# A change to a kernel

A Trainium2 kernel in raw Bass. Each change is traced through the code before it is run; then its result is given, and at the end why.

## The inputs

The reference program's inputs, by name, type and shape:

~~~text
L0_attn_x: float32 [4, 1024, 128]
L0_attn_Wq: float32 [128, 128]
L0_attn_bq: float32 [128]
L0_attn_Wk: float32 [128, 128]
L0_attn_bk: float32 [128]
L0_attn_Wv: float32 [128, 128]
L0_attn_bv: float32 [128]
L0_attn_Wo: float32 [128, 128]
L0_attn_bo: float32 [128]
L0_ffn_centroids: float32 [8, 128]
L0_ffn_ln_g: float32 [8, 128]
L0_ffn_ln_b: float32 [8, 128]
L0_ffn_W1: float32 [8, 128, 512]
L0_ffn_b1: float32 [8, 512]
L0_ffn_W2: float32 [8, 512, 128]
L0_ffn_b2: float32 [8, 128]
L1_attn_Wq: float32 [128, 1024]
L1_attn_Wk: float32 [128, 1024]
L1_attn_Wv: float32 [128, 1024]
L1_attn_Wproj: float32 [1024, 128]
L1_attn_q_rms_w: float32 [64]
L1_attn_k_rms_w: float32 [64]
L1_attn_omega: float32 [16]
L1_attn_u: float32 [16, 64]
L1_ffn_w1_w: float32 [512, 128]
L1_ffn_w1_s: float32 [512]
L1_ffn_w2_w: float32 [512, 128]
L1_ffn_w2_s: float32 [512]
L1_ffn_h1_w: float32 [512, 512]
L1_ffn_h1_s: float32 [512]
L1_ffn_h2_w: float32 [512, 512]
L1_ffn_h2_s: float32 [512]
L1_ffn_w3_w: float32 [128, 512]
L1_ffn_w3_s: float32 [128]
~~~

## The kernel

This version passes the check below. Parts that the changes do not touch are left out, as marked.

~~~python
from contextlib import ExitStack
from itertools import chain
import numpy as np
import concourse.bass as bass
from concourse import mybir
from concourse.alu_op_type import AluOpType as ALU
ACT = mybir.ActivationFunctionType
AX = mybir.AxisListType
F32 = mybir.dt.float32
F32R = mybir.dt.float32r
BF16 = mybir.dt.bfloat16
P = 128
BANK = 512
CHUNK = 512
TILES = CHUNK // P
EPS = 1e-5
POS = 64
# ... lines 18 to 20 left out
class Lane:
    def __init__(self, nc, engine, name, per):
        self.sem, self.engine, self.per, self.base, self.n = nc.alloc_semaphore(name), engine, per, per, 0
        if per:
            engine.sem_inc(self.sem, per)
    def begin(self, it):
        self.base, self.n = it * self.per + self.per, 0
    def did(self, instruction, k=1):
        instruction.then_inc(self.sem, k)
        self.n += k
        return self.n
    def need(self, engine, number):
        if not (isinstance(self.base, int) and self.base + number == 0):
            engine.wait_ge(self.sem, self.base + number)
def settle(*lanes):
    found, said = [x.n for x in lanes], [x.per for x in lanes]
    assert found == said, (found, said)
def interleave(main, side, n_main, n_side):
    given, left = 0.0, 0
    for n, _ in enumerate(main):
        given += n_side / n_main
        while left < given and next(side, "end") != "end":
            left += 1
        if left < given:
            left = given
    for _ in side:
        pass
def barrier(nc):
    nc.all_engine_barrier()
def sbuf(nc, ctx, name, shape, dt=F32):
    return ctx.enter_context(nc.sbuf_tensor(name, shape, dt))
def attention(nc, ps, const, tag, qh, ql, kh, kl, extra, v_of, y_of, groups, heads, seq):
    NB = 4
# ... lines 54 to 62 left out
    RING = 3
# ... lines 64 to 67 left out
    with ExitStack() as ctx:
        QA = [sbuf(nc, ctx, f"{tag}QA{b}", [P, heads, W], F32R) for b in range(NB)]
        KA = [sbuf(nc, ctx, f"{tag}KA{b}", [P, heads, W], F32R) for b in range(NB)]
        QB = [sbuf(nc, ctx, f"{tag}QB{b}", [P, heads, W], F32R) for b in range(NB)] if two else None
        KB = [sbuf(nc, ctx, f"{tag}KB{b}", [P, heads, W], F32R) for b in range(NB)] if two else None
        V = [sbuf(nc, ctx, f"{tag}V{b}", [P, IT, P]) for b in range(NB)]
# ... lines 74 to 77 left out
        spare = sbuf(nc, ctx, f"{tag}spare", [P, RING])
# ... lines 79 to 88 left out
        O = ps[:, 6, :]
        D = ps[:, 7, :]
        ld = [nc.alloc_semaphore(f"{tag}_loaded{b}") for b in range(NB)]
        s1_full = nc.alloc_semaphore(f"{tag}_s1_full")
        s1_free = nc.alloc_semaphore(f"{tag}_s1_free")
        mx_done = nc.alloc_semaphore(f"{tag}_mx_done")
        t_full = nc.alloc_semaphore(f"{tag}_t_full")
        neg_full = nc.alloc_semaphore(f"{tag}_neg_full")
        row_full = [nc.alloc_semaphore(f"{tag}_row_full{b}") for b in range(NB)]
        s2_full = nc.alloc_semaphore(f"{tag}_s2_full")
        p_full = nc.alloc_semaphore(f"{tag}_p_full")
        p_free = nc.alloc_semaphore(f"{tag}_p_free")
        s2_masked = nc.alloc_semaphore(f"{tag}_s2_masked")
        summed = nc.alloc_semaphore(f"{tag}_summed")
        d_copied = nc.alloc_semaphore(f"{tag}_d_copied")
        d_turned = nc.alloc_semaphore(f"{tag}_d_turned")
        r_full = nc.alloc_semaphore(f"{tag}_r_full")
        rb_full = nc.alloc_semaphore(f"{tag}_rb_full")
# ... lines 107 to 113 stand in the diff
        nc.vector.sem_inc(o_done, 1)
        DA = HC if two else 0
        if two:
            nc.gpsimd.sem_inc(summed, R)
            nc.tensor.sem_inc(d_turned, HC)
        for c in range(HC):
            nc.vector.sem_inc(stored[c], 16)
        def load(g, b, first=True, second=True):
            parts = []
            if first:
                parts += [(QA, r, s) for r, s in qh] + [(KA, r, s) for r, s in kh]
                if two:
                    parts += [(QB, r, s) for r, s in ql] + [(KB, r, s) for r, s in kl]
            if second:
                parts += [(KA if k else QA, r, s) for k, r, s in extra]
            for buf, (r0, r1), src in parts:
                nc.sync.dma_start(buf[b][r0:r1, :, :].bitcast(F32), src(g)).then_inc(ld[b], 16)
            if first:
                nc.sync.dma_start(V[b][:, :, :], v_of(g)).then_inc(ld[b], 16)
# ... lines 133 to 161 left out
            nc.tensor.transpose(S1[0][0:heads * IT, 0:P], mx[:, b % 2, :, :].rearrange("p h t -> p (h t)"), const["ident"][:, :]).then_inc(t_full, 1)
# ... lines 163 to 253 left out
                last = nc.tensor.matmul(D[:, t * P:(t + 1) * P], lhs, const["ident"][:, :], start=True, stop=True)
# ... lines 255 to 303 left out
        def step(g, r, b, r1, r2, more, most):
            b1, b2 = (b + 1) % NB, (b + 2) % NB
            ahead = Maxima(g + 2, r2, b2, most, more)
            block(g, r, b, 1, (g, b, 0), ahead, 0, 2 / 3 if more else 1)
            if more:
                block(g + 1, r1, b1, 0, (g, b, 1), ahead, 2 / 3, 1)
        def load_when_free(g, b):
# ... lines 311 to 334 stand in the diff
        ahead = Maxima(1, 0, 1)
        ahead.give(RING / CH)
        block(0, 0, 0, 0, None, ahead, RING / CH, 1)
# ... lines 338 to 346 left out
        for part in range(3):
            finish(groups - 1, NB - 1, 1, part)
        for c in range(HC):
            nc.sync.wait_ge(stored[c], 16 * (groups + 1))
        barrier(nc)
def layernorm(nc, V, A, x, out, stats, mv, rstd, eps, spare, after):
    V.need(nc.vector, after)
    for t in range(TILES):
        V.did(nc.vector.bn_stats(stats[:, t, :], x[:, t, :]))
    V.need(nc.vector, V.n)
# ... lines 357 to 371 stand in the diff
    n = T.did(last)
    T.need(nc.scalar, n)
# ... lines 374 to 437 stand in the diff
    PAIRS = HD // P
    with ExitStack() as ctx:
        wo = sbuf(nc, ctx, "mwo", [P, KC, P])
        bo = sbuf(nc, ctx, "mbo", [P, P])
        cent = sbuf(nc, ctx, "mcent", [P, experts])
        gT, bT = sbuf(nc, ctx, "mg", [P, experts]), sbuf(nc, ctx, "mb", [P, experts])
        w1 = sbuf(nc, ctx, "mw1", [P, experts, hidden])
        b1 = sbuf(nc, ctx, "mb1", [P, experts, FC])
        w2 = sbuf(nc, ctx, "mw2", [P, experts, FC, P])
        b2 = sbuf(nc, ctx, "mb2", [experts, P])
        wq, wk, wv = (sbuf(nc, ctx, f"m{n}", [P, HD]) for n in ("wq", "wk", "wv"))
        wqn, wkn = sbuf(nc, ctx, "mwqn", [P, 1]), sbuf(nc, ctx, "mwkn", [P, 1])
        u, kw = sbuf(nc, ctx, "mu", [heads, dim]), sbuf(nc, ctx, "mkw", [heads, dim])
        usq, us = sbuf(nc, ctx, "musq", [heads, dim]), sbuf(nc, ctx, "mus", [heads, 1])
        G = sbuf(nc, ctx, "mG", [P, heads])
        om, om1, slopes = (sbuf(nc, ctx, f"m{n}", [P, heads]) for n in ("om", "om1", "slopes"))
        iota = sbuf(nc, ctx, "miota", [P, TILES, experts])
        eps, spare = sbuf(nc, ctx, "meps", [P, 1]), sbuf(nc, ctx, "mspare", [P, 1])
# ... lines 456 to 462 stand in the diff
        top = sbuf(nc, ctx, "mtop", [P, TILES])
        eq, oh, ohn = (sbuf(nc, ctx, f"m{n}", [P, TILES, experts]) for n in ("eq", "oh", "ohn"))
        ohT = sbuf(nc, ctx, "mohT", [experts, CHUNK])
        h = sbuf(nc, ctx, "mh", [P, 2, FC, CHUNK])
        sq = sbuf(nc, ctx, "msq", [P, HD])
        ss = sbuf(nc, ctx, "mss", [P, 2 * heads])
        qk = sbuf(nc, ctx, "mqk", [P, 2, HD])
        v = sbuf(nc, ctx, "mval", [P, HD])
        high, low = sbuf(nc, ctx, "mhi", [P, 2, PAIRS, P], F32R), sbuf(nc, ctx, "mlo", [P, 2, PAIRS, P], F32R)
        z, zabs, g, gj = (sbuf(nc, ctx, f"m{n}", [P, TILES, heads]) for n in ("z", "zabs", "slope", "gj"))
# ... lines 473 to 531 stand in the diff
        nc.sync.sem_inc(out_g, 16)
        nc.sync.sem_inc(out_v, 16)
        nc.sync.sem_inc(out_qk, 64)
        def tiled(view):
            return view.rearrange("p (t d) -> p t d", d=P)
        def load(c, T, V, A):
            at = bass.ds(c * CHUNK, CHUNK)
            for lane in (T, V, A):
                lane.need(nc.sync, lane.n)
            nc.sync.dma_start(y[:, :, :], scr["y0"][:, at].rearrange("(k p) n -> p k n", p=P)).then_inc(c_in, 16)
            nc.sync.dma_start(x[:, :, :], ins["x"][at, :].rearrange("(t p) d -> p t d", p=P)).then_inc(c_in, 16)
        def before(c, T, V, A):
            V.need(nc.tensor, V.n)
            A.need(nc.tensor, A.n)
            nc.tensor.wait_ge(c_in, c * 32 + 32)
            nc.vector.wait_ge(c_in, c * 32 + 32)
            for t in range(TILES):
                for k in range(KC):
                    last = nc.tensor.matmul(ps[:, 4, t * P:(t + 1) * P], y[:, k, t * P:(t + 1) * P], wo[:, k, :],
                                            start=k == 0, stop=k == KC - 1)
                if t < TILES - 1:
                    yield
            pr = T.did(last)
            T.need(nc.vector, pr)
# ... lines 556 to 566 stand in the diff
                last = nc.tensor.matmul(ps[:, 6, t * experts:(t + 1) * experts], x1T[:, t * P:(t + 1) * P], cent[:, :],
                                        start=True, stop=True)
            lg = T.did(last)
# ... lines 570 to 598 left out
        def moe(T, V, A):
# ... lines 600 to 607 left out
            for e in range(experts + 1):
# ... lines 609 to 622 left out
                if e:
# ... lines 624 to 635 left out
                    for t in range(TILES):
                        acc_at = V.did(nc.vector.scalar_tensor_tensor(acc[:, t, :], ps[:, 2, t * P:(t + 1) * P], oh[:, t, d:d + 1],
                                                                      acc[:, t, :], ALU.mult, ALU.add))
                    yield
        def handover(T, V, A):
# ... lines 641 to 658 stand in the diff
            nc.sync.dma_start(jpos[:, :], ins["jpos"][bass.ds(c, 1), :, :].rearrange("a p t -> (a p) t")).then_inc(j_in, 16)
            V.need(nc.tensor, V.n)
            A.need(nc.tensor, A.n)
            for t in range(TILES):
                last = nc.tensor.matmul(ps[:, 7, t * heads:(t + 1) * heads], xT[:, t * P:(t + 1) * P], G[:, :], start=True, stop=True)
            gm = T.did(last)
# ... lines 665 to 671 stand in the diff
                    lane, n = out_at[k - 2]
                    lane.need(nc.tensor, n)
                bank = 3 + k % 2 * 2
                pair = ps[:, bank:bank + 2, :].rearrange("p a n -> p (a n)")
                for m in range(2):
                    last = nc.tensor.matmul(ps[:, bank + m, :], xT[:, t * P:(t + 1) * P], (wq, wk, wv)[kind][:, m * BANK:(m + 1) * BANK],
# ... lines 678 to 680 left out
                if kind == 2:
                    nc.scalar.wait_ge(out_v, c * 16 * TILES + (t + 1) * 16)
                    vc = A.did(nc.scalar.activation(v[:, :], pair, ACT.Copy))
                    A.need(nc.sync, vc)
                    nc.sync.dma_start(scr["v1"][at, :][t * P:(t + 1) * P, :], v[:, :]).then_inc(out_v, 16)
                    out_at[k] = A, vc
# ... lines 687 to 699 stand in the diff
                V.need(nc.vector, rc)
                to = qk[:, kind, :].rearrange("p (h d) -> p h d", d=dim)
                out_at[k] = V, V.did(nc.vector.tensor_tensor(to, pair.rearrange("p (h d) -> p h d", d=dim),
# ... lines 703 to 707 left out
            def transpose(k, half):
# ... lines 709 to 731 left out
                if kind == 1 and half == 1:
                    V.need(nc.sync, evac[-1])
                    for n, name in enumerate(("q1", "k1")):
                        for part, buf in enumerate((high, low)):
                            nc.sync.dma_start(scr[name][part, :, at][:, t * P:(t + 1) * P].rearrange("(k p) i -> p k i", p=P),
# ... lines 737 to 757 stand in the diff
            V.need(nc.vector, V.n)
            nc.vector.wait_ge(j_in, c * 16 + 16)
            V.did(nc.vector.tensor_tensor(gj[:, :, :], g[:, :, :], jpos[:, :].unsqueeze(2).to_broadcast([P, TILES, heads]), ALU.mult))
# ... lines 761 to 763 left out
            V.did(nc.vector.tensor_tensor(aug[:, :, 1, :], g[:, :, :], aug[:, :, 0, :].bitcast(F32), ALU.subtract))
            V.need(nc.vector, V.n)
            ag = V.did(nc.vector.tensor_tensor(aug[:, :, 3, :], gj[:, :, :], aug[:, :, 2, :].bitcast(F32), ALU.subtract))
# ... lines 767 to 797 stand in the diff
            for lane in (T, V, A):
                lane.begin(it - 1)
            for e in (nc.sync, nc.tensor, nc.vector, nc.scalar):
# ... lines 801 to 813 stand in the diff
        nc.sync.wait_ge(out_qk, 64 * (steps * TILES + 1))
        barrier(nc)
def final(nc, ps, const, ins, scr, result, tokens, hidden, kc):
    PER = {"T": 19, "V": 36, "A": 15}
    FC = hidden // P
    with ExitStack() as ctx:
        wp = sbuf(nc, ctx, "fwp", [P, kc, P])
        w1, w2 = sbuf(nc, ctx, "fw1", [P, hidden]), sbuf(nc, ctx, "fw2", [P, hidden])
        h1, h2 = sbuf(nc, ctx, "fh1", [P, FC, hidden]), sbuf(nc, ctx, "fh2", [P, FC, hidden])
        w3, s3 = sbuf(nc, ctx, "fw3", [P, FC, P]), sbuf(nc, ctx, "fs3", [P, P])
        sc = sbuf(nc, ctx, "fsc", [P, 4, FC])
        eps, spare = sbuf(nc, ctx, "feps", [P, 1]), sbuf(nc, ctx, "fspare", [P, 1])
        y, x = sbuf(nc, ctx, "fy", [P, kc, CHUNK]), sbuf(nc, ctx, "fx", [P, TILES, P])
        r, x3n, x3, x3l, res = (sbuf(nc, ctx, f"f{n}", [P, TILES, P]) for n in ("r", "x3n", "x3", "x3l", "res"))
# ... lines 828 to 843 stand in the diff
        def tiled(view):
            return view.rearrange("p (t d) -> p t d", d=P)
        def load(c, T, V, A):
            at = bass.ds(c * CHUNK, CHUNK)
            for lane in (T, V, A):
                lane.need(nc.sync, lane.n)
            nc.sync.dma_start(y[:, :, :], scr["y1"][:, at].rearrange("(k p) n -> p k n", p=P)).then_inc(c_in, 16)
            nc.sync.dma_start(x[:, :, :], scr["x2"][at, :].rearrange("(t p) d -> p t d", p=P)).then_inc(c_in, 16)
        def before(c, T, V, A):
            V.need(nc.tensor, V.n)
            A.need(nc.tensor, A.n)
            nc.tensor.wait_ge(c_in, c * 32 + 32)
            nc.vector.wait_ge(c_in, c * 32 + 32)
            for t in range(TILES):
                for k in range(kc):
                    last = nc.tensor.matmul(ps[:, 6, t * P:(t + 1) * P], y[:, k, t * P:(t + 1) * P], wp[:, k, :],
                                            start=k == 0, stop=k == kc - 1)
                if t < TILES - 1:
                    yield
# ... lines 863 to 869 stand in the diff
            turn(nc, T, A, x3n, ps[:, 7, :], xTn, ident)
            yield
# ... lines 872 to 908 left out
        def handover(T, V, A):
            for lane in (A, T, V):
                lane.need(nc.vector, lane.n)
            V.did(nc.vector.tensor_copy(x3l[:, :, :], x3[:, :, :]))
            V.need(nc.vector, V.n)
            V.did(nc.vector.tensor_copy(x3[:, :, :], x3n[:, :, :]))
            V.did(nc.vector.tensor_copy(xT[:, :], xTn[:, :]))
        def after(c, T, V, A):
            V.need(nc.tensor, V.n)
            A.need(nc.tensor, A.n)
            for t in range(TILES):
                for k in range(FC):
                    last = nc.tensor.matmul(ps[:, 5, t * P:(t + 1) * P], hd[:, k, t * P:(t + 1) * P], w3[:, k, :], start=k == 0, stop=k == FC - 1)
                if t % 2 and t < TILES - 1:
                    yield
            pr = T.did(last)
            yield
            T.need(nc.vector, pr)
            V.need(nc.vector, V.n)
            V.did(nc.vector.tensor_tensor(r[:, :, :], tiled(ps[:, 5, :]), s3[:, :].unsqueeze(1).to_broadcast([P, TILES, P]), ALU.mult))
# ... lines 929 to 935 stand in the diff
        def step(c, T, V, A, last_post, next_pre):
            if next_pre:
                load(c + 1, T, V, A)
# ... lines 939 to 952 stand in the diff
        T, V, A = lanes("l", PER["T"], PER["V"], PER["A"])
        with nc.Fori(1, steps - 1) as it:
# ... lines 955 to 963 left out
        final_lanes = lanes("e", 0, 0, 0)
        step(steps - 1, *final_lanes, True, False)
        for _ in after(steps - 1, *final_lanes):
            pass
        nc.sync.wait_ge(out, 16 * (steps + 1))
def build(nc, ins, result, B, S, upto=5):
    tokens = B * S
    H0, H1, DIM1 = 16, 16, 64
    D0 = P // H0
    ps = nc.alloc_psum_tensor("ps", [P, 8, BANK], F32)
    def scratch(name, shape):
        return nc.dram_tensor(name, shape, F32, kind="Internal").ap()
    scr = {"q0": scratch("s_q0", [2, P, tokens]), "k0": scratch("s_k0", [2, P, tokens]), "v0": scratch("s_v0", [tokens, 512]),
           "y0": scratch("s_y0", [512, tokens]), "x2": scratch("s_x2", [tokens, P]), "ku": scratch("s_ku", [H1, DIM1]),
           "q1": scratch("s_q1", [2, H1 * DIM1, tokens]), "k1": scratch("s_k1", [2, H1 * DIM1, tokens]),
           "v1": scratch("s_v1", [tokens, H1 * DIM1]), "g1": scratch("s_g1", [4 * H1, tokens]),
           "y1": scratch("s_y1", [H1 * DIM1, tokens]), "zero": scratch("s_zero", [4 * S])}
    with ExitStack() as ctx:
        const = {n: sbuf(nc, ctx, f"c_{n}", s, d) for n, s, d in (
            ("ident", [P, P], F32), ("identb", [P, P], BF16), ("mask_ji_add", [P, P], BF16), ("mask_ij", [P, BANK], BF16), ("mask_ji", [P, P], F32),
            ("ones", [P, 1], F32), ("zero", [P, BANK], F32), ("pick", [P, 4], F32))}
        c_in, c_set = nc.alloc_semaphore("c_in"), nc.alloc_semaphore("c_set")
# ... lines 986 to 1061 left out
def layout(a):
    f = np.float32
    x = a["L0_attn_x"]
    B, S, _ = x.shape
    E, _, F = a["L0_ffn_W1"].shape
# ... lines 1067 to 1070 left out
    wv = np.zeros((P, 16, 32), f)
    wv[:, :, 0:8] = a["L0_attn_Wv"].T.reshape(P, 16, 8)
    bv = np.zeros((16, 32), f)
# ... lines 1074 to 1076 left out
    wo = np.zeros((16, 32, P), f)
# ... lines 1078 to 1102 left out
    pos = np.arange(S, dtype=f) - f(S // 2)
# ... lines 1104 to 1106 left out
    k0 = np.zeros((P - POS, S), f)
# ... lines 1108 to 1113 left out
    o["iota"] = np.tile(np.arange(E, dtype=f) - E, (TILES, 1))
# ... lines 1115 to 1123 left out
    given, ins = {}, {}
    for name, a in arrays.items():
        given[f"in_{name}"] = np.ascontiguousarray(a)
        ins[name] = nc.dram_tensor(f"in_{name}", a.shape, mybir.dt.from_np(a.dtype), kind="ExternalInput").ap()
# ... lines 1128 to 1131 left out
~~~

## The check

Each version is built for the chip and then run in the instruction-level simulator with its race detector on. The run must end, and the outputs must be finite and agree with the reference within bounds. A version can fail by a data race, a semaphore race, a deadlock, NaN or inf, wrong values, a read of memory that it has not written, or a refusal by the build. The simulator fills memory that was never written with NaN and refuses most reads of bytes that still belong to an earlier tile.

## Change 1, to the kernel above

~~~diff
--- before.py
+++ after.py
@@ -107,7 +107,8 @@
         rb_copied = nc.alloc_semaphore(f"{tag}_rb_copied")
         o_done = nc.alloc_semaphore(f"{tag}_o_done")
         stored = [nc.alloc_semaphore(f"{tag}_stored{c}") for c in range(HC)]
-        setup, zeroed = nc.alloc_semaphore(f"{tag}_setup"), nc.alloc_semaphore(f"{tag}_zeroed")
+        setup = [nc.alloc_semaphore(f"{tag}_setup{b}") for b in range(NB)]
+        zeroed = [nc.alloc_semaphore(f"{tag}_zeroed{b}") for b in range(NB)]
         nc.vector.sem_inc(s1_free, RING)
         nc.scalar.sem_inc(p_full, RING)
         nc.tensor.sem_inc(p_free, R)
@@ -311,24 +312,21 @@
             nc.sync.wait_ge(p_free, (g - NB + 1) * U + R)
             load(g, b)
         for b in range(NB):
+            n = n_zero = 0
             load(b, b, second=False)
-        n = n_zero = 0
-        for b in range(NB):
             for buf, pos, engine, copy in ((QA, const["qpos"], nc.vector, nc.vector.tensor_copy), (KA, const["kpos"], nc.gpsimd, nc.scalar.copy)):
                 for h in range(heads):
-                    copy(buf[b][POS:P, h, :], pos[POS:P, :]).then_inc(setup, 1)
+                    copy(buf[b][POS:P, h, :], pos[POS:P, :]).then_inc(setup[b], 1)
                     n += 1
                 if not two:
-                    engine.memset(buf[b][32:POS, :, :].bitcast(F32), 0.0).then_inc(setup, 1)
+                    engine.memset(buf[b][32:POS, :, :].bitcast(F32), 0.0).then_inc(setup[b], 1)
                     n += 1
                     for h in range(0, heads, 2):
-                        nc.scalar.dma_start(buf[b][24:32, h:h + 2, :].bitcast(F32), const["zeros"].partition_broadcast(8)).then_inc(zeroed, 16)
+                        nc.scalar.dma_start(buf[b][24:32, h:h + 2, :].bitcast(F32), const["zeros"].partition_broadcast(8)).then_inc(zeroed[b], 16)
                         n_zero += 16
-        for engine in (nc.sync, nc.tensor):
-            engine.wait_ge(setup, n)
+            nc.sync.wait_ge(setup[b], n)
             if n_zero:
-                engine.wait_ge(zeroed, n_zero)
-        for b in range(NB):
+                nc.sync.wait_ge(zeroed[b], n_zero)
             load(b, b, first=False)
         nc.vector.sem_inc(neg_full, 1)
         Maxima(0, 0, 0, turn=False).give(1)
@@ -357,15 +355,24 @@
     nc.vector.memset(spare[:, 0:1], 0.0)
     for t in range(TILES):
         V.did(nc.vector.bn_aggr(mv[:, t, :], stats[:, t, :]))
-    V.need(nc.scalar, V.n)
-    A.did(nc.scalar.activation(rstd[:, :], mv[:, :, 1], ACT.Sqrt, bias=eps[:, 0:1]))
-    A.need(nc.vector, A.n)
+    varied = V.n
+    yield
+    V.need(nc.scalar, varied)
+    root = A.did(nc.scalar.activation(rstd[:, :], mv[:, :, 1], ACT.Sqrt, bias=eps[:, 0:1]))
+    yield
+    A.need(nc.vector, root)
     V.did(nc.vector.reciprocal(rstd[:, :], rstd[:, :]))
     V.need(nc.vector, V.n)
     for t in range(TILES):
         V.did(nc.vector.tensor_scalar(out[:, t, :], x[:, t, :], mv[:, t, 0:1], rstd[:, t:t + 1],
                                       ALU.subtract, ALU.mult))
     return V.n
+def at_once(steps):
+    while True:
+        try:
+            next(steps)
+        except StopIteration as end:
+            return end.value
 def turn(nc, T, A, src, bank, dst, ident):
     for t in range(TILES):
         last = nc.tensor.transpose(bank[:, t * P:(t + 1) * P], src[:, t, :], ident)
@@ -374,64 +381,102 @@
     return A.did(nc.scalar.activation(dst[:, :], bank, ACT.Copy))
 def project0(nc, ps, const, ins, scr, tokens, heads):
     scale = float(1.0 / np.sqrt(np.float32(P // heads)))
-    PER = {"T": 7, "V": 8, "A": 3}
+    chunks = tokens // CHUNK
+    STORES = 5
     with ExitStack() as ctx:
         wq, wk = sbuf(nc, ctx, "p0wq", [P, P]), sbuf(nc, ctx, "p0wk", [P, P])
         wv, bv = sbuf(nc, ctx, "p0wv", [P, BANK]), sbuf(nc, ctx, "p0bv", [P, BANK])
         bq, bk = sbuf(nc, ctx, "p0bq", [P, 1]), sbuf(nc, ctx, "p0bk", [P, 1])
-        x = sbuf(nc, ctx, "p0x", [P, TILES, P])
-        xT = sbuf(nc, ctx, "p0xT", [P, CHUNK])
-        full = sbuf(nc, ctx, "p0full", [P, 2, CHUNK])
-        high = sbuf(nc, ctx, "p0high", [P, 2, CHUNK], F32R)
-        low = sbuf(nc, ctx, "p0low", [P, 2, CHUNK], F32R)
-        v = sbuf(nc, ctx, "p0v", [P, TILES, BANK])
-        w_in, x_in, out = (nc.alloc_semaphore(f"p0_{s}") for s in ("w_in", "x_in", "out"))
-        T, V, A = Lane(nc, nc.tensor, "p0_T", PER["T"]), Lane(nc, nc.vector, "p0_V", PER["V"]), Lane(nc, nc.scalar, "p0_A", PER["A"])
+        x = sbuf(nc, ctx, "p0x", [P, 2, TILES, P])
+        xT = sbuf(nc, ctx, "p0xT", [P, 2, CHUNK])
+        full = sbuf(nc, ctx, "p0full", [P, 2, 2, CHUNK])
+        high = sbuf(nc, ctx, "p0high", [P, 2, 2, CHUNK], F32R)
+        low = sbuf(nc, ctx, "p0low", [P, 2, 2, CHUNK], F32R)
+        v = sbuf(nc, ctx, "p0v", [P, 2, TILES, BANK])
+        sem = lambda n: nc.alloc_semaphore(f"p0_{n}")
+        w_in, x_in, stored = sem("w_in"), [sem("x_in0"), sem("x_in1")], [sem("stored0"), sem("stored1")]
+        turned = sem("turned")
+        xT_full = sem("xT_full")
+        product = sem("product")
+        qk_full = sem("qk_full")
+        high_full = sem("high_full")
+        v_full = sem("v_full")
+        low_full = sem("low_full")
+        scaled = sem("scaled")
+        for engine, s, n in ((nc.tensor, turned, 2), (nc.scalar, xT_full, 2), (nc.tensor, product, 12), (nc.scalar, qk_full, 2),
+                             (nc.vector, v_full, 4), (nc.vector, low_full, 4), (nc.sync, stored[0], 16 * STORES),
+                             (nc.sync, stored[1], 16 * STORES)):
+            engine.sem_inc(s, n)
+        def load(c, r, p):
+            nc.sync.wait_ge(turned, c + 1)
+            nc.sync.dma_start(x[:, p, :, :], ins["x"][bass.ds(c * CHUNK, CHUNK), :].rearrange("(t p) d -> p t d", p=P)).then_inc(x_in[p], 16)
+        def transpose(c, r, p):
+            nc.tensor.wait_ge(x_in[p], r * 16 + 16)
+            nc.tensor.wait_ge(xT_full, c + 1)
+            for t in range(TILES):
+                last = nc.tensor.transpose(ps[:, p, t * P:(t + 1) * P], x[:, p, t, :], const["ident"][:, :])
+            last.then_inc(turned, 1)
+            nc.scalar.wait_ge(turned, c + 3)
+            nc.scalar.wait_ge(product, c * 6 + 6)
+            nc.scalar.activation(xT[:, p, :], ps[:, p, :], ACT.Copy).then_inc(xT_full, 1)
+        def project(c, r, p):
+            nc.tensor.wait_ge(xT_full, c + 3)
+            for n, w in enumerate((wq, wk)):
+                nc.tensor.wait_ge(qk_full, c * 2 + n + 1)
+                nc.tensor.matmul(ps[:, 2 + n, :], w[:, :], xT[:, p, :], start=True, stop=True).then_inc(product, 1)
+            for t in range(TILES):
+                nc.tensor.wait_ge(v_full, c * 4 + t + 1)
+                nc.tensor.matmul(ps[:, 4 + t, :], xT[:, p, t * P:(t + 1) * P], wv[:, :], start=True, stop=True).then_inc(product, 1)
+            nc.scalar.wait_ge(stored[p], (r + 1) * 16 * STORES)
+            nc.scalar.wait_ge(low_full, c * 2 + 2)
+            for n, (bias, factor) in enumerate(((bq, scale), (bk, 1.0))):
+                nc.scalar.wait_ge(product, c * 6 + n + 13)
+                nc.scalar.activation(full[:, p, n, :], ps[:, 2 + n, :], ACT.Identity, bias=bias[:, 0:1], scale=factor).then_inc(qk_full, 1)
+            for n in range(2):
+                nc.scalar.wait_ge(qk_full, c * 2 + n + 3)
+                nc.scalar.activation(high[:, p, n, :], full[:, p, n, :], ACT.Copy).then_inc(high_full, 1)
+            nc.vector.wait_ge(stored[p], (r + 1) * 16 * STORES)
+            for t in range(TILES):
+                nc.vector.wait_ge(product, c * 6 + t + 15)
+                nc.vector.tensor_tensor(v[:, p, t, :], ps[:, 4 + t, :], bv[:, :], ALU.add).then_inc(v_full, 1)
+            for n in range(2):
+                nc.vector.wait_ge(high_full, c * 2 + n + 1)
+                nc.vector.tensor_tensor(low[:, p, n, :], full[:, p, n, :], high[:, p, n, :].bitcast(F32), ALU.subtract).then_inc(low_full, 1)
+        def store(c, r, p):
+            at = bass.ds(c * CHUNK, CHUNK)
+            nc.sync.wait_ge(v_full, c * 4 + 8)
+            nc.sync.wait_ge(low_full, c * 2 + 6)
+            nc.sync.dma_start(scr["v0"][at, :].rearrange("(t p) n -> p t n", p=P), v[:, p, :, :]).then_inc(stored[p], 16)
+            for n, name in enumerate(("q0", "k0")):
+                nc.sync.dma_start(scr[name][0, :, at], high[:, p, n, :].bitcast(F32)).then_inc(stored[p], 16)
+                nc.sync.dma_start(scr[name][1, :, at], low[:, p, n, :].bitcast(F32)).then_inc(stored[p], 16)
+        load(0, 0, 0)
+        load(1, 0, 1)
         for d, s in ((wq, ins["wq0"]), (wk, ins["wk0"]), (wv, ins["wv0"]), (bq, ins["bq0"]), (bk, ins["bk0"]),
                      (bv, ins["bv0"].partition_broadcast(P))):
             nc.sync.dma_start(d[:, :], s).then_inc(w_in, 16)
+        transpose(0, 0, 0)
         nc.tensor.wait_ge(w_in, 96)
         nc.vector.wait_ge(w_in, 96)
-        nc.sync.sem_inc(out, 16 * 5)
-        with nc.Fori(0, tokens // CHUNK) as it:
-            for lane in (T, V, A):
-                lane.begin(it)
-            T.need(nc.sync, 0)
-            nc.sync.dma_start(x[:, :, :], ins["x"][bass.ds(it * CHUNK, CHUNK), :].rearrange("(t p) d -> p t d", p=P)).then_inc(x_in, 16)
-            nc.tensor.wait_ge(x_in, it * 16 + 16)
-            V.need(nc.tensor, 0)
-            A.need(nc.tensor, 0)
-            xt = turn(nc, T, A, x, ps[:, 0, :], xT, const["ident"][:, :])
-            A.need(nc.tensor, xt)
-            T.did(nc.tensor.matmul(ps[:, 1, :], wq[:, :], xT[:, :], start=True, stop=True))
-            k_at = T.did(nc.tensor.matmul(ps[:, 2, :], wk[:, :], xT[:, :], start=True, stop=True))
-            v_at = [T.did(nc.tensor.matmul(ps[:, 3 + t, :], xT[:, t * P:(t + 1) * P], wv[:, :], start=True, stop=True))
-                    for t in range(TILES)]
-            nc.vector.wait_ge(out, it * 16 * 5 + 16 * 5)
-            T.need(nc.vector, k_at)
-            V.did(nc.vector.tensor_scalar(full[:, 0, :], ps[:, 1, :], bq[:, 0:1], scale, ALU.add, ALU.mult))
-            f = V.did(nc.vector.tensor_scalar(full[:, 1, :], ps[:, 2, :], bk[:, 0:1], None, ALU.add))
-            V.need(nc.scalar, f)
-            A.did(nc.scalar.activation(high[:, 0, :], full[:, 0, :], ACT.Copy))
-            hi = A.did(nc.scalar.activation(high[:, 1, :], full[:, 1, :], ACT.Copy))
-            for t in range(TILES):
-                T.need(nc.vector, v_at[t])
-                V.did(nc.vector.tensor_tensor(v[:, t, :], ps[:, 3 + t, :], bv[:, :], ALU.add))
-            A.need(nc.vector, hi)
-            for n in range(2):
-                V.did(nc.vector.tensor_tensor(low[:, n, :], full[:, n, :], high[:, n, :].bitcast(F32), ALU.subtract))
-            V.need(nc.sync, V.n)
-            A.need(nc.sync, hi)
-            at = bass.ds(it * CHUNK, CHUNK)
-            nc.sync.dma_start(scr["v0"][at, :].rearrange("(t p) n -> p t n", p=P), v[:, :, :]).then_inc(out, 16)
-            for n, name in enumerate(("q0", "k0")):
-                nc.sync.dma_start(scr[name][0, :, at], high[:, n, :].bitcast(F32)).then_inc(out, 16)
-                nc.sync.dma_start(scr[name][1, :, at], low[:, n, :].bitcast(F32)).then_inc(out, 16)
-        settle(T, V, A)
-        nc.sync.wait_ge(out, 16 * 5 * (tokens // CHUNK + 1))
+        nc.vector.tensor_scalar(bq[:, :], bq[:, :], scale, None, ALU.mult).then_inc(scaled, 1)
+        nc.scalar.wait_ge(scaled, 1)
+        def pair(i, more):
+            for p in range(2):
+                c = i * 2 + p
+                if p == 0 or more:
+                    transpose(c + 1, i + p, 1 - p)
+                if more:
+                    load(c + 2, i + 1, p)
+                project(c, i, p)
+                store(c, i, p)
+        with nc.Fori(0, chunks // 2 - 1) as it:
+            pair(it, True)
+        pair(chunks // 2 - 1, False)
+        for p in range(2):
+            nc.sync.wait_ge(stored[p], 16 * STORES * (chunks // 2 + 1))
         barrier(nc)
 def middle(nc, ps, const, ins, scr, tokens, experts, hidden, heads, dim):
-    PER = {"T": 77, "V": 142, "A": 79}
+    PER = {"T": 77, "V": 143, "A": 79}
     KC = 4
     FC = hidden // P
     HD = heads * dim
@@ -456,7 +501,7 @@
         y, x = sbuf(nc, ctx, "my", [P, KC, CHUNK]), sbuf(nc, ctx, "mx0", [P, TILES, P])
         jpos = sbuf(nc, ctx, "mjpos", [P, TILES])
         r1 = sbuf(nc, ctx, "mr1", [P, TILES, P])
-        x1n, xn, accn, acc, x2 = (sbuf(nc, ctx, f"m{n}", [P, TILES, P]) for n in ("x1", "xn", "accn", "acc", "x2"))
+        x1n, xn, accn, acc, accl, x2 = (sbuf(nc, ctx, f"m{n}", [P, TILES, P]) for n in ("x1", "xn", "accn", "acc", "accl", "x2"))
         xT, x1T, xnTn, xnT = (sbuf(nc, ctx, f"m{n}", [P, CHUNK]) for n in ("xT", "x1T", "xnTn", "xnT"))
         xe = sbuf(nc, ctx, "mxe", [P, 2, CHUNK])
         stats, mv, rstd = sbuf(nc, ctx, "mst", [P, TILES, 6]), sbuf(nc, ctx, "mmv", [P, TILES, 2]), sbuf(nc, ctx, "mrs", [P, TILES])
@@ -473,59 +518,61 @@
         aug = sbuf(nc, ctx, "maug", [P, TILES, P // heads, heads], F32R)
         augT = sbuf(nc, ctx, "maugT", [4 * heads, CHUNK])
         sem = lambda n: nc.alloc_semaphore(f"m_{n}")
-        w_in, c_in, j_in = sem("w_in"), sem("c_in"), sem("j_in")
+        w_first, w_expert, w_rest, c_in, j_in = sem("w_first"), sem("w_expert"), sem("w_rest"), sem("c_in"), sem("j_in")
         out_x, out_g, out_v, out_qk = sem("out_x"), sem("out_g"), sem("out_v"), sem("out_qk")
         s0, s1 = sem("setup_v"), sem("setup_a")
-        weights = [(wo[:, :, :], ins["wo0"]), (bo[:, :], ins["bo0"].partition_broadcast(P)), (cent[:, :], ins["cent"]),
-                   (gT[:, :], ins["ln_g"]), (bT[:, :], ins["ln_b"]), (w1[:, :, :], ins["w1"]), (b1[:, :, :], ins["b1"]),
-                   (w2[:, :, :, :], ins["w2"]), (b2[:, :], ins["b2"]), (wq[:, :], ins["wq1"]), (wk[:, :], ins["wk1"]),
-                   (wv[:, :], ins["wv1"]), (wqn[:, :], ins["qn"]), (wkn[:, :], ins["kn"]), (u[:, :], ins["u"]),
-                   (kw[:, :], ins["kn_row"].partition_broadcast(heads)), (om[:, :], ins["omega"].partition_broadcast(P)),
-                   (slopes[:, :], ins["slopes"].partition_broadcast(P)),
-                   (iota[:, :, :], ins["iota"].partition_broadcast(P))]
-        for d, s in weights:
-            nc.sync.dma_start(d, s).then_inc(w_in, 16)
-        n_w = 16 * len(weights)
-        for e in (nc.tensor, nc.vector, nc.scalar):
-            e.wait_ge(w_in, n_w)
+        first_weights = [(wo[:, :, :], ins["wo0"]), (bo[:, :], ins["bo0"].partition_broadcast(P)), (cent[:, :], ins["cent"]),
+                         (b2[:, :], ins["b2"]), (iota[:, :, :], ins["iota"].partition_broadcast(P))]
+        expert_weights = [(gT[:, :], ins["ln_g"]), (bT[:, :], ins["ln_b"]), (w1[:, :, :], ins["w1"]), (b1[:, :, :], ins["b1"]),
+                          (w2[:, :, :, :], ins["w2"])]
+        other_weights = [(u[:, :], ins["u"]), (kw[:, :], ins["kn_row"].partition_broadcast(heads)), (wk[:, :], ins["wk1"]),
+                         (om[:, :], ins["omega"].partition_broadcast(P)), (slopes[:, :], ins["slopes"].partition_broadcast(P)),
+                         (wqn[:, :], ins["qn"]), (wkn[:, :], ins["kn"]), (wq[:, :], ins["wq1"]), (wv[:, :], ins["wv1"])]
+        n_rest = 16 * len(other_weights)
+        def fetch(weights, semaphore):
+            for d, s in weights:
+                nc.sync.dma_start(d, s).then_inc(semaphore, 16)
         dv, ac = [0], [0]
         def dve(ins_):
             dv[0] += 1
             ins_.then_inc(s0, 1)
             nc.vector.wait_ge(s0, dv[0])
-        def act(ins_):
-            ac[0] += 1
-            nc.vector.wait_ge(s1, ac[0])
-            return ins_
-        dve(nc.vector.memset(eps[:, :], EPS))
-        dve(nc.vector.memset(aug[:, :, :, :].bitcast(F32), 0.0))
-        dve(nc.vector.tensor_scalar(wqn[:, :], wqn[:, :], float(1.0 / np.sqrt(dim)), None, ALU.mult))
-        dve(nc.vector.tensor_tensor(usq[:, :], u[:, :], u[:, :], ALU.mult))
-        dve(nc.vector.tensor_reduce(us[:, :], usq[:, :], axis=AX.X, op=ALU.add))
-        nc.scalar.wait_ge(s0, dv[0])
-        nc.scalar.activation(us[:, :], us[:, :], ACT.Sqrt).then_inc(s1, 1)
-        nc.vector.wait_ge(s1, 1)
-        dve(nc.vector.tensor_scalar(us[:, :], us[:, :], 1e-6, None, ALU.max))
-        dve(nc.vector.reciprocal(us[:, :], us[:, :]))
-        dve(nc.vector.scalar_tensor_tensor(usq[:, :], u[:, :], us[:, 0:1], kw[:, :], ALU.mult, ALU.mult))
-        nc.sync.wait_ge(s0, dv[0])
-        nc.sync.dma_start(scr["ku"], usq[:, :]).then_inc(w_in, 16)
-        nc.sync.wait_ge(w_in, n_w + 16)
-        nc.sync.dma_start(sq[:, 0:HD], scr["ku"].rearrange("h d -> (h d)").partition_broadcast(P)).then_inc(w_in, 16)
-        nc.vector.wait_ge(w_in, n_w + 32)
-        dve(nc.vector.tensor_tensor(sq[:, 0:HD], sq[:, 0:HD], wk[:, :], ALU.mult))
-        dve(nc.vector.tensor_reduce(G[:, :], sq[:, 0:HD].rearrange("p (h d) -> p h d", d=dim), axis=AX.X, op=ALU.add))
-        dve(nc.vector.tensor_scalar(G[:, :], G[:, :], float(1.0 / np.sqrt(dim)), None, ALU.mult))
-        dve(nc.vector.scalar_tensor_tensor(om1[:, :], om[:, :], -1.0, om[:, :], ALU.mult, ALU.max))
-        nc.scalar.wait_ge(s0, dv[0])
-        nc.scalar.activation(om1[:, :], om1[:, :], ACT.Exp, scale=-1.0).then_inc(s1, 1)
-        nc.scalar.wait_ge(s1, 2)
-        nc.scalar.activation(om1[:, :], om1[:, :], ACT.Ln, bias=1.0).then_inc(s1, 1)
-        nc.vector.wait_ge(s1, 3)
-        dve(nc.vector.scalar_tensor_tensor(om[:, :], om[:, :], 0.0, om1[:, :], ALU.max, ALU.add))
-        dve(nc.vector.tensor_tensor(om[:, :], om[:, :], slopes[:, :], ALU.mult))
-        nc.tensor.wait_ge(s0, dv[0])
-        nc.scalar.wait_ge(s0, dv[0])
+        def prepare():
+            nc.vector.wait_ge(w_rest, n_rest)
+            nc.scalar.wait_ge(w_rest, n_rest)
+            dve(nc.vector.memset(aug[:, :, :, :].bitcast(F32), 0.0))
+            dve(nc.vector.tensor_scalar(wqn[:, :], wqn[:, :], float(1.0 / np.sqrt(dim)), None, ALU.mult))
+            dve(nc.vector.tensor_tensor(usq[:, :], u[:, :], u[:, :], ALU.mult))
+            dve(nc.vector.tensor_reduce(us[:, :], usq[:, :], axis=AX.X, op=ALU.add))
+            yield
+            nc.scalar.wait_ge(s0, dv[0])
+            nc.scalar.activation(us[:, :], us[:, :], ACT.Sqrt).then_inc(s1, 1)
+            yield
+            nc.vector.wait_ge(s1, 1)
+            dve(nc.vector.tensor_scalar(us[:, :], us[:, :], 1e-6, None, ALU.max))
+            dve(nc.vector.reciprocal(us[:, :], us[:, :]))
+            dve(nc.vector.scalar_tensor_tensor(usq[:, :], u[:, :], us[:, 0:1], kw[:, :], ALU.mult, ALU.mult))
+            yield
+            nc.sync.wait_ge(s0, dv[0])
+            nc.sync.dma_start(scr["ku"], usq[:, :]).then_inc(w_rest, 16)
+            nc.sync.wait_ge(w_rest, n_rest + 16)
+            nc.sync.dma_start(sq[:, 0:HD], scr["ku"].rearrange("h d -> (h d)").partition_broadcast(P)).then_inc(w_rest, 16)
+            yield
+            yield
+            nc.vector.wait_ge(w_rest, n_rest + 32)
+            dve(nc.vector.tensor_tensor(sq[:, 0:HD], sq[:, 0:HD], wk[:, :], ALU.mult))
+            dve(nc.vector.tensor_reduce(G[:, :], sq[:, 0:HD].rearrange("p (h d) -> p h d", d=dim), axis=AX.X, op=ALU.add))
+            dve(nc.vector.tensor_scalar(G[:, :], G[:, :], float(1.0 / np.sqrt(dim)), None, ALU.mult))
+            dve(nc.vector.scalar_tensor_tensor(om1[:, :], om[:, :], -1.0, om[:, :], ALU.mult, ALU.max))
+            nc.scalar.wait_ge(s0, dv[0])
+            nc.scalar.activation(om1[:, :], om1[:, :], ACT.Exp, scale=-1.0).then_inc(s1, 1)
+            yield
+            nc.scalar.wait_ge(s1, 2)
+            nc.scalar.activation(om1[:, :], om1[:, :], ACT.Ln, bias=1.0).then_inc(s1, 1)
+            yield
+            nc.vector.wait_ge(s1, 3)
+            dve(nc.vector.scalar_tensor_tensor(om[:, :], om[:, :], 0.0, om1[:, :], ALU.max, ALU.add))
+            dve(nc.vector.tensor_tensor(om[:, :], om[:, :], slopes[:, :], ALU.mult))
         ident = const["ident"][:, :]
         steps = tokens // CHUNK
         nc.sync.sem_inc(out_x, 16)
@@ -556,11 +603,11 @@
             V.did(nc.vector.tensor_tensor(r1[:, :, :], tiled(ps[:, 4, :]), x[:, :, :], ALU.add))
             V.need(nc.vector, V.n)
             V.did(nc.vector.tensor_tensor(r1[:, :, :], r1[:, :, :], bo[:, :].unsqueeze(1).to_broadcast([P, TILES, P]), ALU.add))
-            n1 = layernorm(nc, V, A, r1, x1n, stats, mv, rstd, eps, spare, V.n)
+            n1 = yield from layernorm(nc, V, A, r1, x1n, stats, mv, rstd, eps, spare, V.n)
             yield
             V.need(nc.tensor, n1)
             a = turn(nc, T, A, x1n, ps[:, 5, :], x1T, ident)
-            n = layernorm(nc, V, A, x1n, xn, stats, mv, rstd, eps, spare, n1)
+            n = yield from layernorm(nc, V, A, x1n, xn, stats, mv, rstd, eps, spare, n1)
             yield
             A.need(nc.tensor, a)
             for t in range(TILES):
@@ -641,18 +688,21 @@
             A.need(nc.vector, A.n)
             T.need(nc.vector, T.n)
             V.need(nc.vector, V.n)
+            V.did(nc.vector.tensor_copy(accl[:, :, :], acc[:, :, :]))
+            V.need(nc.vector, V.n)
             V.did(nc.vector.tensor_copy(acc[:, :, :], accn[:, :, :]))
             V.did(nc.vector.tensor_copy(oh[:, :, :], ohn[:, :, :]))
             V.did(nc.vector.tensor_copy(xnT[:, :], xnTn[:, :]))
         def ending(c, T, V, A):
             nc.vector.wait_ge(out_x, c * 16 + 16)
-            n2 = layernorm(nc, V, A, acc, x2, stats, mv, rstd, eps, spare, V.n)
+            n2 = yield from layernorm(nc, V, A, accl, x2, stats, mv, rstd, eps, spare, V.n)
             V.need(nc.sync, n2)
             nc.sync.dma_start(scr["x2"][bass.ds(c * CHUNK, CHUNK), :].rearrange("(t p) d -> p t d", p=P), x2[:, :, :]).then_inc(out_x, 16)
             V.need(nc.tensor, n2)
             A.need(nc.tensor, A.n)
-            a = turn(nc, T, A, x2, ps[:, 2, :], xT, ident)
-            A.need(nc.tensor, a)
+            yield
+            turn(nc, T, A, x2, ps[:, 7, :], xT, ident)
+            yield
         def after(c, T, V, A):
             at = bass.ds(c * CHUNK, CHUNK)
             V.need(nc.sync, V.n)
@@ -665,7 +715,7 @@
             T.need(nc.scalar, gm)
             zc = A.did(nc.scalar.activation(z[:, :, :].rearrange("p t h -> p (t h)"), ps[:, 7, 0:TILES * heads], ACT.Copy))
             items = [(t, kind) for t in range(TILES) for kind in range(3)]
-            out_at, turned, evac = {}, {}, []
+            out_at, turned, squared, rooted, evac = {}, {}, {}, {}, []
             def multiply(k):
                 t, kind = items[k]
                 if k >= 2:
@@ -687,13 +737,21 @@
                     return
                 if reduced:
                     V.need(nc.scalar, reduced[-1])
-                sqd = A.did(nc.scalar.activation(sq[:, 0:HD], pair, ACT.Square))
-                A.need(nc.vector, sqd)
+                squared[k] = A.did(nc.scalar.activation(sq[:, 0:HD], pair, ACT.Square))
+            def reduce(k):
+                t, kind = items[k]
+                A.need(nc.vector, squared[k])
                 ssn = ss[:, kind * heads:(kind + 1) * heads]
                 reduced.append(V.did(nc.vector.tensor_reduce(ssn, sq[:, 0:HD].rearrange("p (h d) -> p h d", d=dim), axis=AX.X, op=ALU.add)))
+            def root(k):
+                ssn = ss[:, items[k][1] * heads:(items[k][1] + 1) * heads]
                 V.need(nc.scalar, reduced[-1])
-                sr = A.did(nc.scalar.activation(ssn, ssn, ACT.Sqrt, scale=1.0 / dim, bias=eps[:, 0:1]))
-                A.need(nc.vector, sr)
+                rooted[k] = A.did(nc.scalar.activation(ssn, ssn, ACT.Sqrt, scale=1.0 / dim, bias=eps[:, 0:1]))
+            def scale(k):
+                t, kind = items[k]
+                pair = ps[:, 3 + k % 2 * 2:5 + k % 2 * 2, :].rearrange("p a n -> p (a n)")
+                ssn = ss[:, kind * heads:(kind + 1) * heads]
+                A.need(nc.vector, rooted[k])
                 rc = V.did(nc.vector.reciprocal(ssn, ssn))
                 if k >= 3:
                     T.need(nc.vector, turned[k - 3])
@@ -737,21 +795,33 @@
                                               buf[:, n, :, :].bitcast(F32)).then_inc(out_qk, 16)
             reduced = []
             for k in range(len(items) + 1):
+                normed = k < len(items) and items[k][1] < 2
                 if k < len(items):
                     multiply(k)
                 yield
                 if k:
                     transpose(k - 1, 0)
-                    yield
+                if normed:
+                    reduce(k)
+                yield
+                if normed:
+                    root(k)
+                yield
+                if k:
                     transpose(k - 1, 1)
-                    yield
+                if normed:
+                    scale(k)
+                yield
+        def gates(c, T, V, A):
+            at = bass.ds(c * CHUNK, CHUNK)
             V.need(nc.vector, V.n)
             z1 = V.did(nc.vector.scalar_tensor_tensor(zabs[:, :, :], z[:, :, :], -1.0, z[:, :, :], ALU.mult, ALU.max))
             V.need(nc.scalar, z1)
             A.did(nc.scalar.activation(zabs[:, :, :], zabs[:, :, :], ACT.Exp, scale=-1.0))
             A.need(nc.scalar, A.n)
-            A.did(nc.scalar.activation(zabs[:, :, :], zabs[:, :, :], ACT.Ln, bias=1.0))
-            A.need(nc.vector, A.n)
+            ln = A.did(nc.scalar.activation(zabs[:, :, :], zabs[:, :, :], ACT.Ln, bias=1.0))
+            yield
+            A.need(nc.vector, ln)
             V.did(nc.vector.scalar_tensor_tensor(g[:, :, :], z[:, :, :], 0.0, zabs[:, :, :], ALU.max, ALU.add))
             V.need(nc.vector, V.n)
             V.did(nc.vector.tensor_tensor(g[:, :, :], g[:, :, :], om[:, :].unsqueeze(1).to_broadcast([P, TILES, heads]), ALU.mult))
@@ -767,31 +837,43 @@
             yield
             V.need(nc.tensor, ag)
             for t in range(TILES):
-                last = nc.tensor.transpose(ps[:, 6, t * P:(t + 1) * P],
+                last = nc.tensor.transpose(ps[:, 3, t * P:(t + 1) * P],
                                            aug[:, t, :, :].rearrange("p a h -> p (a h)").bitcast(F32), ident)
             tr = T.did(last)
             T.need(nc.scalar, tr)
             nc.scalar.wait_ge(out_g, c * 16 + 16)
-            at_ = A.did(nc.scalar.activation(augT[:, :], ps[0:4 * heads, 6, :], ACT.Copy))
+            at_ = A.did(nc.scalar.activation(augT[:, :], ps[0:4 * heads, 3, :], ACT.Copy))
             A.need(nc.sync, at_)
             nc.sync.dma_start(scr["g1"][:, at], augT[:, :]).then_inc(out_g, 16)
             yield
-        def step(c, T, V, A, last_post, next_pre):
-            if next_pre:
+        def beside(c, T, V, A, more):
+            yield from ending(c - 1, T, V, A)
+            yield from after(c - 1, T, V, A)
+            last = [gates(c - 1, T, V, A)] + ([before(c + 1, T, V, A)] if more else [])
+            while last:
+                last = [stream for stream in last if next(stream, "end") != "end"]
+                yield
+        def step(c, T, V, A, side, n_side, more):
+            if more:
                 load(c + 1, T, V, A)
-            side = chain(*([after(c - 1, T, V, A)] if last_post else []), *([before(c + 1, T, V, A)] if next_pre else []))
-            interleave(moe(T, V, A), side, MOE_YIELDS, (AFTER_YIELDS if last_post else 0) + (BEFORE_YIELDS if next_pre else 0))
-            ending(c, T, V, A)
-            if next_pre:
-                handover(T, V, A)
-        MOE_YIELDS, AFTER_YIELDS, BEFORE_YIELDS = 8 * experts, 39, 8
+            interleave(moe(T, V, A), side, MOE_YIELDS, n_side)
+            handover(T, V, A)
+        MOE_YIELDS, SIDE_YIELDS, PREPARE_YIELDS = 8 * experts, 76, 20
         lanes = lambda tag, t, v, a: (Lane(nc, nc.tensor, f"m{tag}_T", t), Lane(nc, nc.vector, f"m{tag}_V", v), Lane(nc, nc.scalar, f"m{tag}_A", a))
         first = lanes("f", 0, 0, 0)
+        fetch(first_weights, w_first)
         load(0, *first)
-        for _ in before(0, *first):
-            pass
+        fetch(expert_weights, w_expert)
+        fetch(other_weights, w_rest)
+        dve(nc.vector.memset(eps[:, :], EPS))
+        nc.scalar.wait_ge(s0, dv[0])
+        for engine in (nc.tensor, nc.vector):
+            engine.wait_ge(w_first, 16 * len(first_weights))
+        at_once(before(0, *first))
+        for engine in (nc.tensor, nc.vector, nc.scalar):
+            engine.wait_ge(w_expert, 16 * len(expert_weights))
         handover(*first)
-        step(0, *first, False, True)
+        step(0, *first, chain(prepare(), before(1, *first)), PREPARE_YIELDS, True)
         barrier(nc)
         T, V, A = lanes("l", PER["T"], PER["V"], PER["A"])
         with nc.Fori(1, steps - 1) as it:
@@ -801,13 +883,13 @@
                 for lane in (T, V, A):
                     if lane.engine is not e:
                         lane.need(e, 0)
-            step(it, T, V, A, True, True)
+            step(it, T, V, A, beside(it, T, V, A, True), SIDE_YIELDS, True)
         settle(T, V, A)
         barrier(nc)
         final_lanes = lanes("e", 0, 0, 0)
-        step(steps - 1, *final_lanes, True, False)
-        for _ in after(steps - 1, *final_lanes):
-            pass
+        step(steps - 1, *final_lanes, beside(steps - 1, *final_lanes, False), SIDE_YIELDS, False)
+        for part in (ending, after, gates):
+            at_once(part(steps - 1, *final_lanes))
         nc.sync.wait_ge(out_x, 16 * (steps + 1))
         nc.sync.wait_ge(out_g, 16 * (steps + 1))
         nc.sync.wait_ge(out_v, 16 * (steps * TILES + 1))
@@ -828,16 +910,13 @@
         xT, xTn = sbuf(nc, ctx, "fxT", [P, CHUNK]), sbuf(nc, ctx, "fxTn", [P, CHUNK])
         ha, hb, hc, hd = (sbuf(nc, ctx, f"f{n}", [P, FC, CHUNK]) for n in ("ha", "hb", "hc", "hd"))
         stats, mv, rstd = sbuf(nc, ctx, "fst", [P, TILES, 6]), sbuf(nc, ctx, "fmv", [P, TILES, 2]), sbuf(nc, ctx, "frs", [P, TILES])
-        w_in, c_in, out, s0 = (nc.alloc_semaphore(f"f_{n}") for n in ("w_in", "c_in", "out", "s0"))
-        weights = [(wp[:, :, :], ins["wproj"]), (w1[:, :], ins["fw1"]), (w2[:, :], ins["fw2"]), (h1[:, :, :], ins["fh1"]),
-                   (h2[:, :, :], ins["fh2"]), (w3[:, :, :], ins["fw3"]), (s3[:, :], ins["fs3"].partition_broadcast(P)),
-                   (sc[:, :, :], ins["fsc"])]
-        for d, s in weights:
-            nc.sync.dma_start(d, s).then_inc(w_in, 16)
+        wp_in, w_in, c_in, out, s0 = (nc.alloc_semaphore(f"f_{n}") for n in ("wp_in", "w_in", "c_in", "out", "s0"))
+        weights = [(w1[:, :], ins["fw1"]), (w2[:, :], ins["fw2"]), (sc[:, :, :], ins["fsc"]), (h1[:, :, :], ins["fh1"]),
+                   (h2[:, :, :], ins["fh2"]), (w3[:, :, :], ins["fw3"]), (s3[:, :], ins["fs3"].partition_broadcast(P))]
+        nc.sync.dma_start(wp[:, :, :], ins["wproj"]).then_inc(wp_in, 16)
+        nc.tensor.wait_ge(wp_in, 16)
         nc.vector.memset(eps[:, :], EPS).then_inc(s0, 1)
         nc.scalar.wait_ge(s0, 1)
-        for e in (nc.tensor, nc.vector, nc.scalar):
-            e.wait_ge(w_in, 16 * len(weights))
         nc.sync.sem_inc(out, 16)
         ident = const["ident"][:, :]
         steps = tokens // CHUNK
@@ -863,7 +942,7 @@
             pr = T.did(last)
             T.need(nc.vector, pr)
             V.did(nc.vector.tensor_tensor(r[:, :, :], tiled(ps[:, 6, :]), x[:, :, :], ALU.add))
-            n3 = layernorm(nc, V, A, r, x3n, stats, mv, rstd, eps, spare, V.n)
+            n3 = yield from layernorm(nc, V, A, r, x3n, stats, mv, rstd, eps, spare, V.n)
             yield
             yield
             V.need(nc.tensor, n3)
@@ -929,7 +1008,7 @@
             V.need(nc.vector, V.n)
             V.did(nc.vector.tensor_tensor(r[:, :, :], r[:, :, :], x3l[:, :, :], ALU.add))
             nc.vector.wait_ge(out, c * 16 + 16)
-            n4 = layernorm(nc, V, A, r, res, stats, mv, rstd, eps, spare, V.n)
+            n4 = yield from layernorm(nc, V, A, r, res, stats, mv, rstd, eps, spare, V.n)
             V.need(nc.sync, n4)
             nc.sync.dma_start(result[bass.ds(c * CHUNK, CHUNK), :].rearrange("(t p) d -> p t d", p=P), res[:, :, :]).then_inc(out, 16)
             yield
@@ -939,14 +1018,18 @@
             side = chain(*([after(c - 1, T, V, A)] if last_post else []), *([before(c + 1, T, V, A)] if next_pre else []))
             interleave(network(T, V, A), side, NETWORK_YIELDS, (AFTER_YIELDS if last_post else 0) + (BEFORE_YIELDS if next_pre else 0) + 1)
             handover(T, V, A)
-        NETWORK_YIELDS, AFTER_YIELDS, BEFORE_YIELDS = 2 * FC + 4 * FC, 3, 6
+        NETWORK_YIELDS, AFTER_YIELDS, BEFORE_YIELDS = 2 * FC + 4 * FC, 5, 8
         lanes = lambda tag, t, v, a: (Lane(nc, nc.tensor, f"f{tag}_T", t), Lane(nc, nc.vector, f"f{tag}_V", v), Lane(nc, nc.scalar, f"f{tag}_A", a))
         nc.vector.memset(x3[:, :, :], 0.0).then_inc(s0, 1)
         nc.vector.wait_ge(s0, 2)
         first = lanes("f", 0, 0, 0)
         load(0, *first)
+        for d, source in weights:
+            nc.sync.dma_start(d, source).then_inc(w_in, 16)
         for _ in before(0, *first):
             pass
+        for engine in (nc.tensor, nc.vector, nc.scalar):
+            engine.wait_ge(w_in, 16 * len(weights))
         handover(*first)
         step(0, *first, False, True)
         barrier(nc)
~~~

### Trace

1. The hunks in order.
   - attention semaphores: `setup`, `zeroed` become lists of NB = 4.
   - attention start: loads and setup per slot b; only `nc.sync` waits for `setup[b]`, `zeroed[b]`; buffers QA, KA.
   - `layernorm` becomes a generator; `at_once` is new.
   - `project0` is rewritten: double buffers, banks 0 to 7, new semaphores.
   - `middle`: V 142 to 143, new `accl`, weights split over `w_first`, `w_expert`, `w_rest`, `prepare` run beside moe, `ending` moved one chunk later (bank 7), `after` split with `reduce/root/scale`, `gates` moved to bank 3.
   - `final`: `wp_in` split off, weights waited for later, yield constants.

2. Attention counts. Per b, `n` and `n_zero` restart at 0, and every increment of that pass goes to `setup[b]` or `zeroed[b]`. Sync waits for the sum of all of them, so the mix of vector, scalar and gpsimd order does not matter. The first-part DMA targets and the setup rows are as before.

3. Is the tensor engine still ordered after setup, now that its own wait is gone? Sync waits, then `load(b, b, first=False)` issues the `extra` DMAs, each adding 16 to `ld[b]`. A tensor wait on the full `ld[b]` is then ordered after setup, provided `extra` is not empty. The calls of `attention` (in 986 to 1061) and the `ld` waits are left out, so this cannot be closed from print. The printed structure, a second load that exists only for `extra`, supports it but does not prove it for both calls.

4. `project0` slots. Initial values: turned 2, xT_full 2, product 12, qk_full 2, v_full 4, low_full 4, stored 80 each.
   - `load(c)` waits turned c+1. c=0 and 1 pass at once; c=2 needs 3, which transpose 0 gives. That frees x slot 0.
   - `transpose(c+1, i + p, 1 - p)`: for p=0, chunk 2i+1, r=i, slot 1; for p=1, chunk 2i+2, r=i+1, slot 0. The waits `r * 16 + 16` on `x_in[p]` fit.
   - Bank p is rewritten by chunk c after xT_full c+1, which is copy c-2 done (3+c-2). xT slot p is overwritten after product 6c+6, which is project c-2 complete (12+6(c-1)).

5. `project0` readers.
   - Bank 2+n: the tensor waits qk_full 2c+n+1, equal to the evacuation of (c-1, n). Bank 4+t: v_full 4c+t+1, the same form.
   - Scalar reads at product 6c+n+13 = 12+6c+n+1; vector at 6c+t+15 = 12+6c+2+t+1. These are the producing matmuls.
   - `full` and `high` slot p: low_full 2c+2 is both subtractions of c-2, and stored (r+1)·80 is the r earlier stores plus the initial value. `low` and `v` are held by vector's own stored wait.
   - Store: v_full 4c+8 and low_full 2c+6 are chunk c complete.

   Could a stored wait be met by a mixture of DMAs? The next five on that slot are issued only after v_full and low_full of the chunk whose engines already passed the wait, so the count is all or nothing. The DMA page of the Trainium skill says only the full 16 means landed; these waits take the full total.

6. `project0` arithmetic. `scale*in + bias` with bq multiplied by scale equals (in + bq)·scale. The ScalarE page states that form of ACTIVATE. Scalar reads bq and bk after `scaled`, which vector raises after all six weight DMAs (96). The last pair with more False transposes chunk chunks-1, which the previous trip loaded, then projects both. End waits are 80·(chunks/2+1). Every wait names an increment emitted earlier, so no cycle appears.

7. `layernorm` as generator. Each caller uses `yield from`, so the return value is kept. Could other V work between yields spoil `stats`, `mv` or `rstd`? In `beside`, `ending` is exhausted before `after`, and `before` starts later beside `gates`, which uses none of these. `varied` and `root` are fixed numbers. The square root waits for `varied`, past all earlier vector users of `rstd`. No gap is left.

8. Weights in `middle`. The lists hold 5 + 5 + 9 = 19 entries, the old 19. Tensor and vector wait for `w_first` before `before(0)`; printed uses there are wo, bo, cent. All three engines wait for `w_expert` before moe. Whether the left-out part of `before` touches gT or bT is not visible. `eps` is waited for by scalar.

   In `prepare`, vector and scalar wait w_rest 144. The `ku` DMA makes 160 and sync waits 160; the broadcast makes 176 and vector waits 176. Does the 160 disturb a waiter of 144? Sync waits for s0, which follows vector's wait, and vector waited for s1, which follows scalar's wait. Tensor has no wait for wq, wk, wv, G or wqn, but their readers in `after` come past `barrier(nc)` following step 0, where vector had waited for w_rest 144 and every `dve`.

9. `accl` and the shift. Handover copies acc to accl after waiting on A, T and V, waits V, then overwrites acc from accn. So accl holds chunk c when moe(c+1) writes acc. The added copy is exactly V 143. `ending(c-1)` waits out_x (c-1)·16+16: trip 1 gives 16, the initial value; trip 2 gives 32, the store of chunk 0. The last chunk is ended by `at_once(part(...))` after the final handover, and the total 16·(steps+1) holds.

   Handover in the last step now copies stale accn, ohn, xnTn, all written earlier and not used afterwards.

10. Bank 7 and xT. `ending` turns x2 into bank 7 after V.need(n2) and A.need(A.n) on tensor; these cover earlier evacuations. `after` begins with `A.need(nc.tensor, A.n)`, so gm's writes in bank 7 and reads of xT follow the scalar copy. moe's printed PSUM read is bank 2; its other banks are left out, though `after` already ran beside it on banks 3 to 7.

11. The split of `after`. At k=0: multiply, reduce, root, scale; at k=1 multiply(1) on banks 5, 6, transpose(0) after scale(0) set `out_at[0]`. multiply(2) waits out_at[0] before banks 3, 4. Square(k+1) waits reduced[-1] before rewriting `sq`. root(k) takes reduced[-1] in the same trip as reduce(k). For kind 2, `normed` is false and out_at comes from the scalar copy. Scalar and vector never read one pair together: scale waits rooted[k], later than the Square on scalar.

12. `gates` beside `before`. Printed banks of `before` are 4, 5, 6; gates moved from 6 to 3. The last reader of bank 3 is item 10's vector scale, below `ag`, for which tensor waits. `before` opens with V.need and A.need at the full counts, covering item 11 in banks 5 and 6. Vector reads z after scale waited on scalar counts above zc. Lines 570 to 598 could name another bank; they are not shown.

13. `final`. `before(0)` uses wp (wp_in) and eps; w1 to s3 are awaited by three engines before handover and network. The constants 5 and 8 match the two yields that `layernorm` adds to `after` and to `before`. `after` and `before` remain chained, so r and stats do not overlap.

14. The riskiest access is the tensor read of QA and KA after the removed setup wait, closed by sync's `wait_ge(setup[b], n)` ahead of the `extra` DMAs on `ld[b]` where `extra` is not empty; a data race there is the chief remaining risk. Next come gates in bank 3 beside unseen lines of `before`. No certain fault follows from the printed code, so the forecast is that it passes.

Verdict before the run: it passes the check (chance of passing: 77 in 100).

### Result

The version read memory that it had not written, or went out of bounds.

~~~text
RuntimeError: Attempt to read data for sbuf tensor macc (id: 85) accessed memory that's potentially conflicting with
  - a0QA3 (line 51, 
~~~

## Trying a fix

The message names a read of `macc` (id 85), which is `acc` in `middle`, at bytes last held by attention's `a0QA3`. Its "line 51" is the `return` in `sbuf`, where `a0QA3` was allocated; the rest is cut. `handover` now begins with `tensor_copy(accl[:, :, :], acc[:, :, :])`, the line that set the fault off. `handover(*first)` runs after `before(0, *first)` and before any `moe`. Before the change, `handover` only wrote `acc`, from `accn`; now its first call reads `acc` unwritten. Step 9 counted only the later calls. A repair can write `acc` once before that call, ordered on vector. A `dve` memset beside the one of `eps` does so and leaves the 143 counted vector instructions alone. `final` already zeroes `x3` for its matching copy.

~~~diff
--- before.py
+++ after.py
@@ -867,4 +867,5 @@
         fetch(other_weights, w_rest)
         dve(nc.vector.memset(eps[:, :], EPS))
+        dve(nc.vector.memset(acc[:, :, :], 0.0))
         nc.scalar.wait_ge(s0, dv[0])
         for engine in (nc.tensor, nc.vector):
~~~

The first copy reads zeros that `dve` has already waited for, and the second `handover` replaces them in `accl` before `ending(0)` reads it. `s0` rises by one, but every later wait uses `dv[0]`, so scalar waits for 2 and the rest follow. No lane count or space changes. What remains is a fault in code after this point that the stop hid, such as bank 3 beside left-out lines of `before`; a pass is likely. Chance of passing: 85 in 100.

The patched version passed the check.

The run confirms that one write of `acc` ahead of the first `handover` is enough for the check; the patched version was not run on a chip. The patch only quiets the check: the zeros go into `accl` and are replaced before `ending(0)` reads them, so the outputs do not depend on them. It costs one memset and its wait. By the printed code, leaving the `accl` copy out of `handover(*first)` would also do; that version was not run.

## Why change 1 failed

The deciding rule is the checker's, stated under "The check": the simulator refuses most reads of bytes that still belong to an earlier tile, and it refused this copy's although the value is not used. Before the change `handover` wrote `acc` without reading it, which kept its first touch a write.

The copied values were never needed: `ending(0)` reads `accl` only after the next handover refills it. By that code order a chip would carry stale bytes into `accl` and overwrite them before use.

The trace in hindsight. Step 9 is where it went wrong, by omission. It says "So accl holds chunk c when moe(c+1) writes acc" and then examines `ending` in trips 1 and 2 and the last handover, but never `handover(*first)`, before `step(0, ...)`. It even asked of the last call whether accn, ohn and xnTn had been written earlier, and did not ask the same of `acc` at the first.

Step 14 then ranked a data race in attention first and the gates in bank 3 next; the failure was of neither kind. Its sentence "No certain fault follows from the printed code" rests on the same gap: the first handover had not been traced. The patched version's pass shows that neither of those two risks made the check fail.

To carry over. When a change adds a read of a buffer that is carried from one call or trip to the next, trace the first time that read runs, and find who wrote its bytes by then.
